# A change to a kernel

A Trainium2 kernel in raw Bass. Each change is traced through the code before it is run; then its result is given, and at the end why.

## The inputs

From the reference program:

~~~python
kernel_name = 'mk_hybrid_d1_jaxref_r8_3efc69'
~~~

The reference program's inputs, by name, type and shape:

~~~text
L0_attn_a_x: float32 [16, 256, 128]
L0_attn_a_Wq: float32 [128, 128]
L0_attn_a_bq: float32 [128]
L0_attn_a_Wk: float32 [128, 128]
L0_attn_a_bk: float32 [128]
L0_attn_a_Wv: float32 [128, 128]
L0_attn_a_bv: float32 [128]
L0_attn_a_Wo: float32 [128, 128]
L0_attn_a_bo: float32 [128]
L0_attn_a_nrope_freq: float32 [1]
L0_attn_b_attn_w: float32 [384, 128]
L0_attn_b_attn_b: float32 [384]
L0_attn_b_out_w: float32 [128, 128]
L0_attn_b_out_b: float32 [128]
L0_ffn_w1_w: float32 [512, 128]
L0_ffn_w1_s: float32 [512]
L0_ffn_w2_w: float32 [512, 128]
L0_ffn_w2_s: float32 [512]
L0_ffn_h1_w: float32 [512, 512]
L0_ffn_h1_s: float32 [512]
L0_ffn_h2_w: float32 [512, 512]
L0_ffn_h2_s: float32 [512]
L0_ffn_w3_w: float32 [128, 512]
L0_ffn_w3_s: float32 [128]
~~~

## The kernel

This version passes the check below. Parts that the changes do not touch are left out, as marked.

~~~python
from contextlib import ExitStack
import concourse.bass as bass
import numpy as np
from concourse import mybir
F32 = mybir.dt.float32
F32R = mybir.dt.float32r
BF16 = mybir.dt.bfloat16
I32 = mybir.dt.int32
ALU = mybir.AluOpType
ACT = mybir.ActivationFunctionType
AX = mybir.AxisListType
P = 128
B, T, E = 16, 256, 128
SEQS = 2
TOK = SEQS * T
TILES = TOK // P
BLOCKS = B * T // TOK
HID = 512
KC = HID // P
WCOLS = 2 * HID + 2 * KC * HID + KC * E
HA, DA = 2, 64
# ... lines 22 to 28 left out
GROUPS = 4
QUART = P // GROUPS
# ... lines 31 to 39 left out
class Block:
    def __init__(self, pair, odd):
        self.pair, self.odd = pair, odd
        self.t = 2 * pair + odd
    def after(self, n):
        return Block(self.pair + (self.odd + n) // 2, (self.odd + n) % 2)
class Stage:
    def __init__(self, **parts):
        self.parts = parts
    def __getitem__(self, name):
        return self.parts[name]
def is_block(b, t):
    return isinstance(b.t, int) and b.t == t
def build(nc, io):
    ctx = ExitStack()
    with ctx:
        scope = [ctx]
        def sb(name, shape, dt=F32):
            return scope[-1].enter_context(nc.sbuf_tensor(name, shape, dt))
        def sem(name):
            return ctx.enter_context(nc.semaphore(name))
        banks5 = ctx.enter_context(nc.psum_tensor("banks5", [P, 5, 512], F32))
# ... lines 62 to 101 left out
        class Norm:
# ... lines 103 to 134 left out
            def pe(self, pe, b, bank):
                pe.wait_ge(self.xn, TILES * (b.t + 1))
                for s in range(TILES):
                    last = nc.tensor.transpose(bank[:, s * P:(s + 1) * P], xn[:, s, :], ident[:, :])
# ... lines 139 to 141 left out
        def mm(out, lhsT, rhs, start=True, stop=True):
            return nc.tensor.matmul(out, lhsT, rhs, start=start, stop=stop)
        def project(bank, w, xT):
            return mm(bank[:, :], w, xT)
        def token_major(bank, xT, w):
            for s in range(TILES):
                last = mm(bank[:, s * P:(s + 1) * P], xT[:, s * P:(s + 1) * P], w)
# ... lines 149 to 151 left out
        def wait(engine, semaphore, value):
            if not isinstance(value, int) or value > 0:
                engine.wait_ge(semaphore, value)
        LAST = BLOCKS - 1
        FIRST_BLOCK, SECOND_BLOCK = Block(0, 0), Block(0, 1)
        LAST_BLOCK = Block(BLOCKS // 2 - 1, 1)
        def run_inner(engine, body):
            last = BLOCKS // 2 - 1
# ... lines 160 to 170 left out
        o_dram = nc.dram_tensor("b_o_dram", (GROUPS, P, TOK), F32)
# ... lines 172 to 194 left out
        def attention_a(link):
# ... lines 196 to 237 left out
            s_nm = sem("a_negative_max")
            s_ex = sem("a_exponentials")
# ... lines 240 to 247 left out
            s_done = sem("a_x_updated")
# ... lines 249 to 252 left out
            UNITS = SEQS * HA
# ... lines 254 to 290 left out
            def pe_T(pe, n):
# ... lines 292 to 311 left out
            def pe_scores(pe, b, s):
# ... lines 313 to 315 left out
                for qt in range(2):
                    for h in range(HA):
                        at = slice(DA * h, DA * (h + 1))
                        last = mm(score[:, h, qt * T:(qt + 1) * T],
# ... lines 320 to 322 left out
            def pe_probT(pe, b, s, h):
                pe.wait_ge(s_no[h], SEQS * b.t + s + 1)
                wait(pe, s_pc[h], SEQS * b.t + s)
                for kc in range(2):
                    for qt in range(2):
                        last = nc.tensor.transpose(pT_bank[h][:, kc * T + qt * P:kc * T + (qt + 1) * P],
                                                   prob[s][:, h, qt, kc * P:(kc + 1) * P], ident[:, :])
                last.then_inc(s_pt[h], 1)
            def pe_pv(pe, b, s):
# ... lines 332 to 336 left out
                for kc in range(2):
                    for h in range(HA):
                        at = slice(DA * h, DA * (h + 1))
                        last = mm(o_bank[at, s * T:(s + 1) * T], v[b.odd][:, 2 * s + kc, at], probT[h][:, kc, :],
                                  start=kc == 0, stop=kc == 1)
                last.then_inc(s_pv, 1)
            def pe_out(pe, b, bank=y_bank):
                pe.wait_ge(s_oc, b.t + 1)
                token_major(bank, oT, wA[:, WO, :]).then_inc(s_y, 1)
            def pe_body(pe, b, before, one, two):
                n1, n2 = b.after(1), b.after(2)
                if one:
                    pe_proj(pe, n1, "k")
                pe_scores(pe, b, 1)
                if one:
                    pe_proj(pe, n1, "kr")
                for h in range(HA):
                    pe_probT(pe, b, 0, h)
                if before:
                    pe_out(pe, b.after(-1))
                pe_pv(pe, b, 0)
                if one:
                    pe_proj(pe, n1, "v")
                if two:
                    pe_T(pe, n2)
                if one:
                    pe_scores(pe, n1, 0)
                for h in (1, 0):
                    pe_probT(pe, b, 1, h)
                if two:
                    pe_proj(pe, n2, "q")
                    pe_proj(pe, n2, "qr")
                pe_pv(pe, b, 1)
# ... lines 370 to 409 left out
            def act_exp(act, b, s):
                act.wait_ge(s_nm, SEQS * b.t + s + 1)
                for h in range(HA):
                    wait(act, s_pt[h], SEQS * (b.t - 1) + s + 1)
                    for qt in range(2):
                        last = nc.scalar.activation(prob[s][:, h, qt, :], score[:, h, qt * T:(qt + 1) * T], ACT.Exp,
# ... lines 416 to 423 left out
            def act_normalise(act, b, s):
                act.wait_ge(s_in_, SEQS * b.t + s + 1)
                act.wait_ge(s_ex, UNITS * b.t + HA * (s + 1))
                for qt in range(2):
                    last = nc.scalar.activation(prob[s][:, 1, qt, :], prob[s][:, 1, qt, :], ACT.Copy,
                                                scale=inv[s][:, 1, qt:qt + 1])
                last.then_inc(s_no[1], 1)
            def act_out(act, b):
                act.wait_ge(s_pv, SEQS * (b.t + 1))
                wait(act, s_y, b.t)
# ... lines 434 to 476 left out
            def dve_rope(dve, n, which):
                t = n.t
                k = which in ("k", "kr")
                if which in ("q", "k"):
                    dve.wait_ge(s_k if k else s_q, t + 1)
                    dve.wait_ge(s_ro, 2 * t + k)
                    nc.vector.scalar_tensor_tensor(
                        out=as_seqs(straight[:, :]), in0=as_seqs(misc[1][:, :]), scalar=col("bk" if k else "bq"),
                        in1=C[:, :].unsqueeze(1).to_broadcast([P, SEQS, T]), op0=ALU.add, op1=ALU.mult).then_inc(s_st, 1)
                else:
                    dve.wait_ge(s_kr if k else s_qr, t + 1)
                    nc.vector.scalar_tensor_tensor(
                        out=as_seqs(turned[:, :]), in0=as_seqs(misc[0][:, :]), scalar=col("bkr" if k else "bqr"),
                        in1=S[:, :].unsqueeze(1).to_broadcast([P, SEQS, T]), op0=ALU.add, op1=ALU.mult).then_inc(s_tu, 1)
            def dve_v(dve, n):
                dve.wait_ge(s_v, n.t + 1)
                nc.vector.tensor_tensor(v[n.odd][:, :, :], tiles_of(misc[1]), row4("bv"), ALU.add).then_inc(s_vr, 1)
            def dve_max(dve, b, s):
# ... lines 495 to 498 left out
                nc.vector.tensor_scalar_mul(nm[s][:, :, :], mx[s][:, :, :], -SCALE_A).then_inc(s_nm, 1)
            def dve_inverse(dve, b, s):
                dve.wait_ge(s_ex, UNITS * b.t + HA * (s + 1))
                nc.vector.reciprocal(inv[s][:, :, :], total[s][:, :, :]).then_inc(s_in_, 1)
            def dve_normalise(dve, b, s):
                dve.wait_ge(s_in_, SEQS * b.t + s + 1)
                for qt in range(2):
                    last = nc.vector.tensor_scalar_mul(prob[s][:, 0, qt, :], prob[s][:, 0, qt, :],
                                                       inv[s][:, 0, qt:qt + 1])
                last.then_inc(s_no[0], 1)
            def dve_update(dve, b, bank=y_bank):
                dve.wait_ge(s_y, b.t + 1)
                dve.wait_ge(s_bo, b.t + 1)
                nc.vector.tensor_tensor(xblk(b.t), tiles_of(bank), xblk(b.t), ALU.add).then_inc(s_done, 1)
# ... lines 513 to 575 left out
            def pool_rope(pool, n, k):
                pool.wait_ge(s_st, 2 * n.t + k + 1)
                pool.wait_ge(s_tu, 2 * n.t + k + 1)
                nc.gpsimd.tensor_tensor((kT if k else qT)[n.odd][:, :], straight[:, :], turned[:, :],
                                        ALU.add).then_inc(s_ro, 1)
            def pool_body(pool, b, before, one, two):
                nc.gpsimd.tensor_tensor(xblk(b.t), xblk(b.t), row4("bo"), ALU.add).then_inc(s_bo, 1)
# ... lines 583 to 591 left out
            def pool_program(pool):
# ... lines 593 to 603 left out
                nc.gpsimd.tensor_tensor(xblk(LAST), xblk(LAST), row4("bo"), ALU.add).then_inc(s_bo, 1)
# ... lines 605 to 610 left out
        ffn = {}
        GENERAL = ((0, 0), (0, 1), (1, 0))
        WHOLE = ((0, 0), (0, 1))
        def ffn_weights():
# ... lines 615 to 621 left out
            sc = sb("f_scales", [P, 2, KC])
# ... lines 623 to 642 left out
            def act_piece(act, b):
                act.wait_ge(s_w[b.odd], 16 * (b.pair + 1))
# ... lines 645 to 650 left out
            def dve_piece(dve, b):
                dve.wait_ge(s_lo, b.t + 1)
                nc.vector.tensor_scalar(stage[:, b.odd, :], wlo[:, bass.ds(piece * b.t, piece)].bitcast(F32), 0.0, None,
                                        ALU.not_equal, ALU.add, accum_out=some[:, bass.ds(b.t, 1)]).then_inc(s_sm, 1)
            def dve_scales(dve):
                dve.wait_ge(s_in, 32)
                s1, s2 = COLS["s1"][0], COLS["s2"][0]
                nc.vector.tensor_scalar_mul(sc[:, 0, :], cols[:, s1:s1 + KC], 0.5).then_inc(s_sc, 1)
                dve.wait_ge(s_sc, 1)
                nc.vector.tensor_tensor(sc[:, 1, :], sc[:, 0, :], cols[:, s2:s2 + KC], ALU.mult).then_inc(s_sc, 1)
# ... lines 661 to 667 left out
            def pe_total(pe):
                pe.wait_ge(s_cnt, 1)
                pe.wait_ge(s_sc, 3)
                mm(banks[1][0:1, 0:1], some_row[:, :], ones[:, :]).then_inc(s_all, 1)
# ... lines 672 to 678 left out
        def feed_forward(layer, link):
            F = layer
# ... lines 681 to 685 left out
            th, uu, hf, gf, yT, sc = (ffn[k] for k in ("th", "u", "hf", "gf", "yT", "sc"))
            t_bank = banks[0]
            a_bank, b_bank = [banks[1], banks[3]], [banks[2], banks[4]]
# ... lines 689 to 692 left out
            s_ab = sem(f"{F}_gate_products")
            s_th = sem(f"{F}_tanh")
            s_u = sem(f"{F}_gate")
            s_hf = [sem(f"{F}_hidden{i}") for i in range(2)]
# ... lines 697 to 705 left out
            s_done = sem(f"{F}_x_updated")
            def product(out, w, x, kcs, sl, parts):
                terms = [(w[i][:, kc, sl], x[j][kc]) for kc in range(kcs) for i, j in parts]
# ... lines 709 to 725 stand in the diff
                w = ffn["h2" if second else "h1"]
                ready = s_glo if second else s_hlo
                for c in range(KC):
                    pe.wait_ge(s_ghi[c % 2], 4 * t + 2 * second + c // 2)
                    for kc in range(KC):
                        if c == 0:
                            pe.wait_ge(ready[kc % 2], (4 * t if second else 2 * t) + kc // 2 + 1)
                        for n, (i, j) in enumerate(parts):
                            last = mm(z_bank[c % 2], w[i][:, kc, c * P:(c + 1) * P], x[j][:, kc, :],
                                      start=kc == 0 and n == 0, stop=kc == KC - 1 and n == len(parts) - 1)
                    last.then_inc(s_z, 1)
                    if beside:
                        beside(c)
            def pe_down(pe, b, parts):
                t = b.t
                for slot in range(2):
                    pe.wait_ge(s_glo[slot], 4 * t + 4)
                x = [[part[:, kc, :] for kc in range(KC)] for part in (g2hi, g2lo)]
                product(y_bank, ffn["w3"], x, KC, slice(0, E), parts).then_inc(s_y, 1)
            def pe_yT(pe, b):
                pe.wait_ge(s_ys, b.t + 1)
                for s in range(TILES):
                    last = nc.tensor.transpose(y_bank[:, s * P:(s + 1) * P], yT[:, s * P:(s + 1) * P], ident[:, :])
                last.then_inc(s_yt, 1)
            def pe_T(pe, n):
                norm.pe(pe, n, t_bank)
            def pe_blocks(pe, parts):
                prev, nxt = link["prev"], link["next"]
                def body(pe, b, before, one, two):
# ... lines 755 to 772 left out
                    if before:
                        if not one:
                            pe.wait_ge(s_done, b.t - 1)
                        pe_down(pe, b.after(-1), parts)
# ... lines 777 to 780 left out
            def pe_tail(pe, parts, at):
                if at == 0:
                    pe.wait_ge(s_done, LAST)
                    pe_down(pe, LAST_BLOCK, parts)
                else:
                    pe_yT(pe, LAST_BLOCK)
# ... lines 787 to 796 stand in the diff
                act.wait_ge(s_z, 2 * KC * b.t + KC * second + c + 1)
                act.wait_ge(s_glo[c % 2], 4 * b.t + 2 * second + c // 2)
                scale = col("h2s" if second else "h1s", c)
                nc.scalar.activation(gf[c % 2][:, :], z_bank[c % 2], ACT.Gelu, scale=scale).then_inc(s_gf, 1)
                nc.scalar.activation(hi[:, c, :], z_bank[c % 2], ACT.Gelu, scale=scale).then_inc(s_ghi[c % 2], 1)
            def act_body(act, b, before, one, two):
                nxt = link["next"]
                n1, n2 = b.after(1), b.after(2)
                for c in range(KC):
                    act_gelu(act, b, False, c)
                    if one:
                        act_tanh(act, n1, c)
# ... lines 809 to 818 left out
            def act_down(act, b):
                act.wait_ge(s_y, b.t + 1)
                wait(act, s_yt, b.t)
# ... lines 822 to 827 left out
            def act_tail(act):
                act_down(act, LAST_BLOCK)
            def dve_xlo(dve, n):
# ... lines 831 to 844 stand in the diff
            def dve_down(dve, b):
                dve.wait_ge(s_yt, b.t + 1)
                nc.vector.tensor_tensor(xblk(b.t), tiles_of(y_bank), xblk(b.t), ALU.add).then_inc(s_done, 1)
            def dve_body(dve, b, before, one, two):
                prev, nxt = link["prev"], link["next"]
                n1, n2 = b.after(1), b.after(2)
                for c in range(KC):
                    if nxt:
                        nxt["dve_front"](dve, b, "first", c)
                    if one:
                        dve_gate(dve, n1, c)
                    if is_block(b, 0):
# ... lines 857 to 875 left out
            def pool_hlo(pool, n, c):
# ... lines 877 to 903 left out
            return Stage(done=s_done, norm=norm, products=s_z, hi_written=s_ghi, gates_read=s_hf, split_written=s_xlo,
                         pe_T=pe_T, pe_gate=pe_gate, pe_blocks=pe_blocks, pe_tail=pe_tail, act_xhi=act_xhi,
                         act_tanh=act_tanh, act=act_program, act_tail=act_tail, dve_xlo=dve_xlo, dve_gate=dve_gate,
                         dve=dve_program, dve_tail=dve_tail, pool_hlo=pool_hlo, pool=pool_program)
        def attention_b(link):
            WQ, WK, WV, WO = range(4)
            REP = 2 * DB
            PAIRS, HALVES = 2, 2
            qs, ks = h_split
# ... lines 913 to 915 left out
            mx = [sb(f"b_max{i}", [P, SEQS, 2, GROUPS, PAIRS]) for i in range(HALVES)]
            nmT = [sb(f"b_negative_max{i}", [2 * GROUPS, TOK], F32R) for i in range(HALVES)]
            o_sb = sb("b_o", [P, GROUPS, TOK])
            oT = sb("b_oT", [P, TOK])
            den = sb("b_den", [P, TOK])
            inv = sb("b_inv", [P, TOK])
            oTn = sb("b_oTn", [P, TOK])
# ... lines 923 to 928 stand in the diff
            s_xT = sem("b_xnT_ready")
            s_q, s_k, s_v = sem("b_q_product"), sem("b_k_product"), sem("b_v_product")
            s_hi, s_lo, s_vr = sem("b_hi_ready"), sem("b_lo_ready"), sem("b_v_ready")
            s_st = [sem(f"b_rows_stored{i}") for i in range(2)]
            s_ld = [[sem(f"b_rows_loaded{half}_{i}") for i in range(2)] for half in range(HALVES)]
            s_p1 = sem("b_first_scores")
            s_red = sem("b_segments_reduced")
            s_mx = sem("b_max_ready")
            s_mt = sem("b_max_transposed")
            s_nm = sem("b_negative_max_ready")
            s_ml = [[sem(f"b_max_rows_loaded{half}_{i}") for i in range(2)] for half in range(HALVES)]
            s_p2 = sem("b_second_scores")
            s_ex = sem("b_exponentials")
# ... lines 942 to 944 left out
            s_oc = sem("b_output_copied")
            s_os = sem("b_output_stored")
            s_inv = sem("b_inverse_denominator")
            s_ol = sem("b_output_loaded")
            s_on = sem("b_output_normalised")
            s_y = sem("b_projected")
            s_bo = sem("b_bias_added_to_x")
            s_done = sem("b_x_updated")
            STEPS = SEQS * GROUPS
# ... lines 954 to 960 stand in the diff
                return n // SEQS, n % SEQS
            def rows_of(j):
                return slice(QUART * j, QUART * (j + 1))
            def pe_T(pe, n):
# ... lines 965 to 973 left out
            def pe_out(pe, b):
                pe.wait_ge(s_on, b.t + 2)
                token_major(misc, oTn, wB[:, WO, :]).then_inc(s_y, 1)
            def pe_first(pe, m, n):
                g, s = group(n)
                if n % HALF == 0:
                    pe.wait_ge(s_ld[n // HALF][m.odd], LOADS * (m.pair + 1))
                at = s * T
                q, k = qs[m.odd], ks[m.odd]
                for p in range(PAIRS):
                    wait(pe, s_red, UNITS * m.t + PAIRS * n + p - 1)
                    for j in (2 * p, 2 * p + 1):
                        out = first_pass[:, j, 0:3 * P].rearrange("p (c k) -> p c k", c=3)
                        mm(out[:, 0:3:2, :], ident_b[:, :], mask[:, 0:2, :], start=True, stop=False)
                for c, (qt, kt) in enumerate(((0, 0), (1, 0), (1, 1))):
                    for j in range(GROUPS):
                        last = mm(first_pass[:, j, c * P:(c + 1) * P], q[rows_of(j), g, at + qt * P:at + (qt + 1) * P],
                                  k[rows_of(j), g, at + kt * P:at + (kt + 1) * P], start=False, stop=c == 2)
                last.then_inc(s_p1, 1)
            def pe_maxT(pe, m, half):
                pe.wait_ge(s_mx, 2 * (HALVES * m.t + half + 1))
                for s in range(SEQS):
                    for qt in range(2):
                        tile = 2 * s + qt
# ... lines 998 to 1013 stand in the diff
                g, s = group(n)
                pe.wait_ge(s_ms, UNITS * b.t + PAIRS * (n + 1))
                if s == 0:
                    wait(pe, s_oc, GROUPS * b.t + g)
                if n == 0:
                    pe.wait_ge(s_vr, b.t + 1)
                for kc in range(2):
                    for j in range(GROUPS):
                        pr = prob[n % 2][:, j // 2, :, j % 2, :]
                        last = mm(o_bank[QUART * j:QUART * j + REP, s * T + kc * P:(s + 1) * T],
                                  va[b.odd][:, 2 * s + kc, g * GROUPS + j, :],
                                  pr[:, 1:2, :] if kc else pr[:, 0:3:2, :], start=kc == 0, stop=kc == 1)
                last.then_inc(s_pv, 1)
            def pe_step(pe, b, n, before, one, two, parts=None):
                prev, nxt = link["prev"], link["next"]
                n1, n2 = b.after(1), b.after(2)
                if n % HALF == 0:
                    pe.wait_ge(s_ml[n // HALF][b.odd], 16 * (b.pair + 1))
                if is_block(b, 0) and n == 0:
                    for slot in range(2):
                        pe.wait_ge(prev["hi_written"][slot], 4 * BLOCKS)
# ... lines 1035 to 1040 left out
                if is_block(b, 0) and n == 1:
                    pe.wait_ge(prev["done"], BLOCKS)
                if n:
                    pe_values(pe, b, n - 1)
                if n == MAX1_AT:
                    pe.wait_ge(s_nm, HALVES * b.t + 1)
# ... lines 1047 to 1049 left out
                if two and n == T_AT:
                    pe.wait_ge(s_nm, HALVES * (b.t + 1))
                    pe_T(pe, n2)
# ... lines 1053 to 1056 left out
                if one and n == V_AT:
                    if two:
                        pe.wait_ge(s_lo, 2 * (b.t + 3))
                    else:
                        pe.wait_ge(s_nm, HALVES * (b.t + 1))
                    pe_v(pe, n1)
# ... lines 1063 to 1083 stand in the diff
                pe_values(pe, b, STEPS - 1)
            def pe_front(pe, b, at, c):
                if is_block(b, LAST - 1):
                    if at == "first" and c == 0:
                        pe.wait_ge(s_wB, 16)
                        pe.wait_ge(link["prev"]["split_written"], BLOCKS)
                        pe_T(pe, FIRST_BLOCK)
# ... lines 1091 to 1100 left out
                    if at == "second" and c == 1:
                        pe_q(pe, SECOND_BLOCK)
                    if at == "second" and c == 2:
                        pe_k(pe, SECOND_BLOCK)
                if is_block(b, LAST):
                    if at == "first" and c == 0:
                        pe.wait_ge(s_cp, 4)
                        for slot in range(2):
                            pe.wait_ge(link["prev"]["gates_read"][slot], 2 * BLOCKS)
                    pe_first(pe, FIRST_BLOCK, c if at == "first" else HALF + c)
                    if at == "second" and c == 1:
                        pe.wait_ge(s_lo, 4)
                        pe_maxT(pe, FIRST_BLOCK, 0)
            def pe_begin(pe, parts):
                pe.wait_ge(s_c, 2)
# ... lines 1116 to 1127 stand in the diff
                    pe_out(pe, LAST_BLOCK)
            def act_xT(act, n):
                act.wait_ge(norm.read, n.t + 1)
                nc.scalar.activation(xnT[n.odd][:, :], misc[:, :], ACT.Copy).then_inc(s_xT, 1)
            def act_hi(act, n, k):
                act.wait_ge(s_k if k else s_q, n.t + 1)
                wait(act, s_st[1 - n.odd], STORES * (n.pair + n.odd))
                nc.scalar.activation(split["k_hi" if k else "q_hi"][:, :], misc[:, :], ACT.Identity,
                                     bias=col("bk_b" if k else "bq_b")).then_inc(s_hi, 1)
            def act_exp(act, b, n, p):
                act.wait_ge(s_p2, UNITS * b.t + PAIRS * n + p + 1)
# ... lines 1139 to 1145 stand in the diff
                if g == 0:
                    wait(act, s_os, 16 * b.t)
                nc.scalar.activation(o_sb[:, g, :], o_bank[:, :], ACT.Copy).then_inc(s_oc, 1)
            def act_max(act, m, half):
                act.wait_ge(s_mt, HALVES * m.t + half + 1)
                wait(act, s_ml[half][1 - m.odd], 16 * (m.pair + m.odd))
                nc.scalar.activation(nmT[half][:, :], misc[0:2 * GROUPS, :], ACT.Copy, scale=-1.0).then_inc(s_nm, 1)
                act.wait_ge(s_nm, HALVES * m.t + half + 1)
                act.wait_ge(s_p1, STEPS * m.t + HALF * (half + 1))
                act.dma_start(qs[m.odd][3 * DB::QUART, 2 * half:2 * half + 2, :].bitcast(F32), nmT[half][:, :].bitcast(F32))\
                    .then_inc(s_ml[half][m.odd], 16)
            def act_body(act, b, before, one, two):
                prev, nxt = link["prev"], link["next"]
                n1, n2 = b.after(1), b.after(2)
                for n in range(STEPS):
                    for p in range(PAIRS):
                        act_exp(act, b, n, p)
                    if is_block(b, 0) and n == 0:
# ... lines 1164 to 1172 left out
                    if two and n == K_AT:
                        act_hi(act, n2, 1)
                    if one and n == MAX0_AT:
                        act_max(act, n1, 0)
# ... lines 1177 to 1184 stand in the diff
            def act_front(act, b, at, c):
                if is_block(b, LAST - 1) and c < 3:
                    n = FIRST_BLOCK if at == "first" else SECOND_BLOCK
# ... lines 1188 to 1191 left out
                if is_block(b, LAST) and (at, c) == ("second", 2):
                    act_max(act, FIRST_BLOCK, 0)
            def act_program(act):
                nc.scalar.preload_act_table(ACT.Exp)
# ... lines 1196 to 1204 left out
            def dve_v(dve, n):
                dve.wait_ge(s_v, n.t + 1)
                nc.vector.tensor_tensor(
                    va[n.odd][:, :, :, 0:DB], misc[:, :].rearrange("p (s h d) -> p s h d", s=TILES, h=HB),
                    row4("bv_b").rearrange("p s (h d) -> p s h d", h=HB), ALU.add).then_inc(s_vr, 1)
            def dve_first(dve, m, n):
                g, s = group(n)
                dve.wait_ge(s_p1, STEPS * m.t + n + 1)
                for p in range(PAIRS):
                    nc.vector.reduce_max(seg[:, g, s, 2 * p:2 * p + 2, :],
                                         first_pass[:, 2 * p:2 * p + 2, 0:3 * P].rearrange("p b (c k) -> p b c k", c=3),
                                         AX.X).then_inc(s_red, 1)
            def dve_max(dve, m, half):
                dve.wait_ge(s_red, UNITS * m.t + UNITS // HALVES * (half + 1))
                wait(dve, s_mt, HALVES * (m.t - 1) + half + 1)
# ... lines 1220 to 1224 left out
            def dve_inverse(dve, b, half):
                if half == 0:
                    dve.wait_ge(s_ol, 32 * (b.t + 1))
                at = slice(half * T, (half + 1) * T)
                nc.vector.reciprocal(inv[:, at], den[:, at]).then_inc(s_inv, 1)
            def dve_down(dve, b):
                dve.wait_ge(s_y, b.t + 1)
                dve.wait_ge(s_bo, b.t + 1)
                nc.vector.tensor_tensor(xblk(b.t), tiles_of(misc), xblk(b.t), ALU.add).then_inc(s_done, 1)
            def dve_body(dve, b, before, one, two):
                prev, nxt = link["prev"], link["next"]
                n1, n2 = b.after(1), b.after(2)
                dve_max(dve, b, 1)
                for n in range(STEPS):
                    if two and n == 0:
                        norm.dve_stats(dve, n2)
                    if two and n == Q_AT + 1:
                        dve_lo(dve, n2, 0)
                    if two and n == K_AT + 1:
# ... lines 1244 to 1250 stand in the diff
                    if is_block(b, 0) and n == 0:
                        prev["dve_tail"](dve)
                    if two and n == T_AT - 1:
# ... lines 1254 to 1273 stand in the diff
                    norm.dve_stats(dve, FIRST_BLOCK)
                if is_block(b, LAST - 1) and at == "first":
                    if c == 0:
                        link["prev"]["norm"].dve_free(dve)
# ... lines 1278 to 1281 left out
                    if c == 3:
                        dve_lo(dve, FIRST_BLOCK, 1)
                        norm.dve_stats(dve, SECOND_BLOCK)
                if is_block(b, LAST - 1) and at == "second":
# ... lines 1286 to 1301 left out
            def dve_tail(dve, c):
# ... lines 1303 to 1305 left out
                if c == KC:
                    dve_down(dve, LAST_BLOCK)
            def pool_mask(pool, b, n, p):
                pr = prob[n % 2][:, p, 0:2, :, :].rearrange("p c b q -> p (c b) q")
                pool.wait_ge(s_ex, UNITS * b.t + PAIRS * n + p + 1)
# ... lines 1311 to 1313 left out
            def pool_normalise(pool, b):
                pool.wait_ge(s_inv, HALVES * (b.t + 1))
                nc.gpsimd.tensor_tensor(oTn[:, :], oT[:, :], inv[:, :], ALU.mult).then_inc(s_on, 1)
            def pool_bias(pool, b):
                pool.wait_ge(link["prev"]["done"], b.t + 1)
                pool.wait_ge(norm.xn, TILES * (b.t + 1))
                nc.gpsimd.tensor_tensor(xblk(b.t), xblk(b.t), row4("bo_b"), ALU.add).then_inc(s_bo, 1)
# ... lines 1321 to 1340 stand in the diff
                if is_block(b, LAST - 1) and c == 0:
                    norm.pool(pool, SECOND_BLOCK)
            def pool_program(pool):
# ... lines 1344 to 1347 left out
            def pool_tail(pool, c):
                if c == 0:
                    pool_bias(pool, LAST_BLOCK)
                if c == 1:
                    pool_normalise(pool, LAST_BLOCK)
# ... lines 1353 to 1358 left out
            def sp_rows(sp, n, v, fresh):
                if not fresh:
                    for half in range(HALVES):
                        sp.wait_ge(s_ld[half][n.odd], v["loaded"])
# ... lines 1363 to 1368 left out
                if fresh:
                    sp.wait_ge(link["prev"]["products"], 2 * KC * (LAST - 1 + n.odd) + KC)
                for half in range(HALVES):
                    if not fresh:
                        sp.wait_ge(s_p2, v["used"][half])
                    g = 2 * half
                    heads = slice(g * GROUPS, (g + 2) * GROUPS)
                    for rows, dram in ((qs, q_dram), (ks, k_dram)):
                        sp.dma_start(rows[n.odd][:, g:g + 2, :].bitcast(F32),
                                     dram[n.odd].ap()[heads].rearrange("(g j) c d t -> (j c d) g t", g=2))\
                            .then_inc(s_ld[half][n.odd], 16)
            def out_values(sp, b):
                return {"copied": value(sp, GROUPS * (b.t + 1)), "stored": value(sp, 16 * (b.t + 1)),
                        "read": value(sp, b.t + 1)}
            def sp_out(sp, b, v):
                sp.wait_ge(s_oc, v["copied"])
                sp.dma_start(o_dram.ap().rearrange("g p t -> p g t"), o_sb[:, :, :]).then_inc(s_os, 16)
                sp.wait_ge(s_os, v["stored"])
                sp.wait_ge(s_on, v["read"])
                view = o_dram.ap().rearrange("g (j r) t -> (g j) r t", r=QUART)
                sp.dma_start(oT[:, :], view[:, 0:DB, :]).then_inc(s_ol, 16)
                sp.dma_start(den[:, :], view[:, DB:REP, :]).then_inc(s_ol, 16)
            def sp_body(sp, b, before, one, two):
                out_at = out_values(sp, b.after(-1)) if before else None
                rows_at = rows_values(sp, b.after(2)) if two else None
                if before:
                    sp_out(sp, b.after(-1), out_at)
                if two:
                    sp_rows(sp, b.after(2), rows_at, False)
            def sp_program(sp):
                sp.wait_ge(s_i, 16 * 4)
                for n in (FIRST_BLOCK, SECOND_BLOCK):
# ... lines 1401 to 1432 left out
        attention_second = attention_b(links[2])
        ffn_second = feed_forward("f2", links[3])
        order = (attention_first, ffn_first, attention_second, ffn_second)
        for at, link in enumerate(links):
# ... lines 1437 to 1439 left out
        def sp_store(sp):
# ... lines 1441 to 1444 left out
            sp.wait_ge(s_out, 16 * BLOCKS)
        def pe_either(pe, program):
            pe.wait_ge(ffn["s_lo"], ffn["n"])
            pe.wait_ge(ffn["s_flag"], 1)
            with pe.If(pe.value_load(ffn["flag"][0:1, 0:1], min_val=0, max_val=P * WCOLS) > 0):
                program(GENERAL)
            with pe.Else():
                program(WHOLE)
# ... lines 1453 to 1467 left out
        def _(dve):
            attention_first["dve_tables"](dve)
            ffn["dve_scales"](dve)
# ... lines 1471 to 1479 left out
        @block.tensor
        def _(pe):
            def from_first_attention(parts):
# ... lines 1483 to 1497 stand in the diff
    A = lambda n: a["L0_attn_a_" + n]
    Bn = lambda n: a["L0_attn_b_" + n]
    Fn = lambda n: a["L0_ffn_" + n]
    swap = np.arange(E).reshape(HA, 4, HALF_A // 2)[:, [0, 1, 3, 2]].reshape(E)
    io = {"x": A("x").reshape(B * T, E)}
    io["wA"] = np.concatenate([A("Wq"), A("Wq")[:, swap], A("Wk"), A("Wk")[:, swap], A("Wv"), A("Wo")], 1)
    chunks = lambda w: w.reshape(-1, P, w.shape[1]).transpose(1, 0, 2).reshape(P, -1)
    io["wF"] = np.concatenate([chunks(Fn(n).T) for n in ("w1_w", "w2_w", "h1_w", "h2_w", "w3_w")], 1)
    qkv = Bn("attn_w").reshape(HB, 3, DB, E).transpose(1, 0, 2, 3).reshape(3, HB * DB, E)
    io["wB"] = np.concatenate([qkv[0].T, qkv[1].T, qkv[2].T, Bn("out_w").T], 1)
    qkv_b = Bn("attn_b").reshape(HB, 3, DB).transpose(1, 0, 2).reshape(3, HB * DB)
    per = lambda v: v.reshape(KC, P).T
# ... lines 1510 to 1532 left out
~~~

## The check

Each version is built for the chip and then run in the instruction-level simulator with its race detector on. The run must end, and the outputs must be finite and agree with the reference within bounds. A version can fail by a data race, a semaphore race, a deadlock, NaN or inf, wrong values, a read of memory that it has not written, or a refusal by the build. The simulator fills memory that was never written with NaN and refuses most reads of bytes that still belong to an earlier tile. The race detector takes semaphore waits and drains, with what follows from them, as order. Queue order serves between TensorE's matmuls and transposes, except in the row-tile case below; on another engine it does not order a compute instruction's write after an earlier compute instruction's read, whatever the distance. It also counts as data races, when nothing orders them, two engines on one PSUM bank and 32-partition quadrant, reads included; two matmuls from different row tiles of one tiling mode into one bank and quadrant; and two Pool instructions in which different Q7 cores both read or both write the same 16 partitions, the cores being counted from each operand's start partition. A wait on an engine's compute instruction covers its earlier compute instructions. Most reads of SBUF or PSUM bytes last written under another tensor's name are refused, padding included.

## Change 1, to the kernel above

~~~diff
--- before.py
+++ after.py
@@ -709,17 +709,20 @@
                 for n, (l, r) in enumerate(terms):
                     last = mm(out, l, r, start=n == 0, stop=n == len(terms) - 1)
                 return last
-            def pe_gate(pe, n, c, parts):
+            def pe_gate(pe, n, c, parts, pair=None):
                 t = n.t
+                slot = c % 2 if pair is None else pair
                 if c == 0:
                     pe.wait_ge(s_xlo, t + 1)
                     pe.wait_ge(s_xhi, t + 1)
                 x = [[xhi[n.odd]], [xlo[n.odd]]]
-                if c >= 2:
+                if pair is not None and c:
+                    pe.wait_ge(s_hf[(c - 1) % 2], 2 * t + (c - 1) // 2 + 1)
+                elif c >= 2:
                     pe.wait_ge(s_hf[c % 2], 2 * t + c // 2)
                 sl = slice(c * P, (c + 1) * P)
-                product(a_bank[c % 2][:, :], ffn["w1"], x, 1, sl, parts)
-                product(b_bank[c % 2][:, :], ffn["w2"], x, 1, sl, parts).then_inc(s_ab, 1)
+                product(a_bank[slot][:, :], ffn["w1"], x, 1, sl, parts)
+                product(b_bank[slot][:, :], ffn["w2"], x, 1, sl, parts).then_inc(s_ab, 1)
             def pe_hidden(pe, b, second, parts, beside=None):
                 t = b.t
                 x = (g1hi, g1lo) if second else (hhi[b.odd], hlo[b.odd])
@@ -787,10 +790,11 @@
             def act_xhi(act, n):
                 act.wait_ge(norm.read, n.t + 1)
                 nc.scalar.activation(xhi[n.odd], t_bank[:, :], ACT.Copy).then_inc(s_xhi, 1)
-            def act_tanh(act, n, c):
+            def act_tanh(act, n, c, pair=None):
+                slot = c % 2 if pair is None else pair
                 act.wait_ge(s_ab, KC * n.t + c + 1)
                 act.wait_ge(s_hf[c % 2], 2 * n.t + c // 2)
-                nc.scalar.activation(th[c % 2][:, :], a_bank[c % 2][:, :], ACT.Tanh,
+                nc.scalar.activation(th[c % 2][:, :], a_bank[slot][:, :], ACT.Tanh,
                                      scale=sc[:, 0, c:c + 1]).then_inc(s_th, 1)
             def act_gelu(act, b, second, c):
                 hi = g2hi if second else g1hi
@@ -831,14 +835,15 @@
                 dve.wait_ge(s_xhi, n.t + 1)
                 nc.vector.tensor_tensor(xlo[n.odd], t_bank[:, :], xhi[n.odd].bitcast(F32),
                                         ALU.subtract).then_inc(s_xlo, 1)
-            def dve_gate(dve, n, c):
+            def dve_gate(dve, n, c, pair=None):
                 t, slot = n.t, c % 2
+                a, b = ((bank[slot if pair is None else pair]) for bank in (a_bank, b_bank))
                 dve.wait_ge(s_th, KC * t + c + 1)
                 nc.vector.scalar_tensor_tensor(out=uu[slot][:, :], in0=th[slot][:, :], scalar=1.0,
-                                               in1=a_bank[slot][:, :], op0=ALU.add, op1=ALU.mult).then_inc(s_u, 1)
+                                               in1=a[:, :], op0=ALU.add, op1=ALU.mult).then_inc(s_u, 1)
                 dve.wait_ge(s_u, KC * t + c + 1)
                 dve.wait_ge(s_hlo[slot], 2 * t + c // 2)
-                nc.vector.scalar_tensor_tensor(out=hf[slot][:, :], in0=b_bank[slot][:, :], scalar=sc[:, 1, c:c + 1],
+                nc.vector.scalar_tensor_tensor(out=hf[slot][:, :], in0=b[:, :], scalar=sc[:, 1, c:c + 1],
                                                in1=uu[slot][:, :], op0=ALU.mult, op1=ALU.mult).then_inc(s_hf[slot], 1)
                 dve.wait_ge(s_hf[slot], 2 * t + c // 2 + 1)
                 nc.vector.tensor_copy(hhi[n.odd][:, c, :], hf[slot][:, :]).then_inc(s_hhi, 1)
@@ -923,6 +928,7 @@
             misc = banks[0]
             first_pass = banks5[:, 1:5, :]
             second_pass = banks3[:, 0:2, :]
+            second_spare = banks5[:, 1:3, :]
             o_bank = banks3[:, 2, :]
             norm = Norm("b")
             s_c = sem("b_buffers_filled")
@@ -954,7 +960,8 @@
             UNITS = STEPS * PAIRS
             HALF = STEPS // HALVES
             MAX1_AT, T_AT, Q_AT, K_AT, V_AT, MAX0_AT, OUT_AT = 0, 1, 2, 3, 4, 5, 6
-            GATE_AT = 2
+            GATE_AT = {3: 0, 5: 1, 6: 2, 7: 3}
+            HEAD_PAIR = 1
             LOADS = 16 * 2
             STORES = 16 * 6
             def group(n):
@@ -998,16 +1005,24 @@
                         last = nc.tensor.transpose(misc[0:2 * GROUPS, tile * P:(tile + 1) * P],
                                                    mx[half][:, s, qt, :, :], ident[:, :])
                 last.then_inc(s_mt, 1)
+            def second_banks(b, p):
+                return second_spare if p and is_block(b, LAST) else second_pass
             def pe_second(pe, b, n, p):
                 g, s = group(n)
-                wait(pe, s_ex, UNITS * b.t + PAIRS * n + p)
+                if is_block(b, LAST):
+                    if (n, p) == (0, 1):
+                        pe.wait_ge(s_red, UNITS * BLOCKS)
+                    pe.wait_ge(s_ex, UNITS * b.t + max(PAIRS * n + p - 1, 0))
+                else:
+                    wait(pe, s_ex, UNITS * b.t + PAIRS * n + p)
                 at = s * T
                 heads = ((0, 2 * p), (1, 2 * p + 1))
+                banks2 = second_banks(b, p)
                 for i, j in heads:
-                    out = second_pass[:, i, 0:3 * P].rearrange("p (c q) -> p c q", c=3)
+                    out = banks2[:, i, 0:3 * P].rearrange("p (c q) -> p c q", c=3)
                     mm(out[:, 0:3:2, :], ks[b.odd][rows_of(j), g, at:at + P], qs[b.odd][rows_of(j), g, at:at + T])
                 for i, j in heads:
-                    last = mm(second_pass[:, i, P:2 * P], ks[b.odd][rows_of(j), g, at + P:at + T],
+                    last = mm(banks2[:, i, P:2 * P], ks[b.odd][rows_of(j), g, at + P:at + T],
                               qs[b.odd][rows_of(j), g, at + P:at + T])
                 last.then_inc(s_p2, 1)
             def pe_values(pe, b, n):
@@ -1063,21 +1078,14 @@
                 if one and n == MAX0_AT:
                     pe.wait_ge(s_vr, b.t + 2)
                     pe_maxT(pe, n1, 0)
+                if before and one and n == OUT_AT:
+                    pe.wait_ge(s_nm, HALVES * (b.t + 1) + 1)
+                    pe_out(pe, b.after(-1))
                 if not one and n == T_AT:
                     pe.wait_ge(s_nm, HALVES * BLOCKS)
                     nxt["pe_T"](pe, FIRST_BLOCK)
-                if not one and GATE_AT <= n < GATE_AT + KC:
-                    pe.wait_ge(s_red, UNITS * BLOCKS)
-                    nxt["pe_gate"](pe, FIRST_BLOCK, n - GATE_AT, parts)
-                if before and n == OUT_AT:
-                    if one:
-                        pe.wait_ge(s_nm, HALVES * (b.t + 1) + 1)
-                    else:
-                        pe.wait_ge(nxt["split_written"], 1)
-                    pe_out(pe, b.after(-1))
-                if not one and n == STEPS - 1:
-                    pe.wait_ge(s_done, LAST)
-                    nxt["pe_T"](pe, SECOND_BLOCK)
+                if not one and n in GATE_AT:
+                    nxt["pe_gate"](pe, FIRST_BLOCK, GATE_AT[n], parts, HEAD_PAIR)
             def pe_body(pe, b, before, one, two, parts=None):
                 for n in range(STEPS):
                     pe_step(pe, b, n, before, one, two, parts)
@@ -1116,12 +1124,13 @@
                 pe_body(pe, FIRST_BLOCK, False, True, True, parts)
             def pe_program(pe):
                 run_inner(pe, pe_body)
-                for n in range(GATE_AT):
-                    pe_step(pe, LAST_BLOCK, n, True, False, False)
             def pe_last(pe, parts):
-                for n in range(GATE_AT, STEPS):
-                    pe_step(pe, LAST_BLOCK, n, True, False, False, parts)
-                pe_values(pe, LAST_BLOCK, STEPS - 1)
+                nxt = link["next"]
+                pe_body(pe, LAST_BLOCK, True, False, False, parts)
+                pe.wait_ge(nxt["split_written"], 1)
+                pe_out(pe, LAST_BLOCK.after(-1))
+                pe.wait_ge(s_done, LAST)
+                nxt["pe_T"](pe, SECOND_BLOCK)
             def pe_tail(pe, at, c):
                 if (at, c) == ("second", KC - 1):
                     pe.wait_ge(link["next"]["split_written"], 3)
@@ -1139,7 +1148,7 @@
                 if p == 0:
                     wait(act, s_pv, STEPS * b.t + n - 1)
                 nc.scalar.activation(prob[n % 2][:, p, :, :, :],
-                                     second_pass[:, :, 0:3 * P].rearrange("p b (c q) -> p c b q", c=3), ACT.Exp,
+                                     second_banks(b, p)[:, :, 0:3 * P].rearrange("p b (c q) -> p c b q", c=3), ACT.Exp,
                                      scale=SCALE_B).then_inc(s_ex, 1)
             def act_out(act, b, g):
                 act.wait_ge(s_pv, STEPS * b.t + SEQS * (g + 1))
@@ -1177,8 +1186,8 @@
                     if not one and n == T_AT:
                         act.wait_ge(s_pv, STEPS * LAST)
                         nxt["act_xhi"](act, FIRST_BLOCK)
-                    if not one and GATE_AT <= n < GATE_AT + KC:
-                        nxt["act_tanh"](act, FIRST_BLOCK, n - GATE_AT)
+                    if not one and n in GATE_AT:
+                        nxt["act_tanh"](act, FIRST_BLOCK, GATE_AT[n], HEAD_PAIR)
                 act_out(act, b, GROUPS - 1)
                 if not one:
                     nxt["act_xhi"](act, SECOND_BLOCK)
@@ -1244,7 +1253,7 @@
                         dve_lo(dve, n2, 1)
                     if one and n == V_AT + 1:
                         dve_v(dve, n1)
-                    if before and n == OUT_AT + 1:
+                    if one and before and n == OUT_AT + 1:
                         dve_down(dve, b.after(-1))
                     if one:
                         dve_first(dve, n1, n)
@@ -1254,20 +1263,24 @@
                         norm.dve_apply(dve, n2, False)
                     if one and n == MAX0_AT - 1:
                         dve_max(dve, n1, 0)
-                    if not one and n == 0:
+                    if one and not two and n == OUT_AT:
                         nxt["norm"].dve_stats(dve, FIRST_BLOCK)
+                    if one and not two and n == STEPS - 1:
                         norm.dve_free(dve)
                         nxt["norm"].dve_apply(dve, FIRST_BLOCK, True)
                     if not one and n == T_AT:
                         nxt["dve_xlo"](dve, FIRST_BLOCK)
                         nxt["norm"].dve_stats(dve, SECOND_BLOCK)
-                    if not one and GATE_AT <= n < GATE_AT + KC:
-                        nxt["dve_gate"](dve, FIRST_BLOCK, n - GATE_AT)
-                    if before and n in (OUT_AT - 2, OUT_AT - 1):
+                    if not one and n in GATE_AT:
+                        nxt["dve_gate"](dve, FIRST_BLOCK, GATE_AT[n], HEAD_PAIR)
+                    if one and before and n in (OUT_AT - 2, OUT_AT - 1):
                         dve_inverse(dve, b.after(-1), n - (OUT_AT - 2))
-                    if not one and n == OUT_AT:
+                    if not one and n == 4:
                         nxt["norm"].dve_apply(dve, SECOND_BLOCK, False)
                 if not one:
+                    for half in range(HALVES):
+                        dve_inverse(dve, b.after(-1), half)
+                    dve_down(dve, b.after(-1))
                     nxt["dve_xlo"](dve, SECOND_BLOCK)
             def dve_front(dve, b, at, c):
                 if is_block(b, LAST - 2) and at == "second":
@@ -1321,20 +1334,22 @@
             def pool_body(pool, b, before, one, two):
                 nxt = link["next"]
                 for n in range(STEPS):
-                    if before and n == OUT_AT:
+                    if one and before and n == OUT_AT:
                         pool_normalise(pool, b.after(-1))
                     pool_mask(pool, b, n, 0)
                     if two and n == 0:
                         norm.pool(pool, b.after(2))
-                    if not one and n == 0:
+                    if one and not two and n == OUT_AT:
                         nxt["norm"].pool(pool, FIRST_BLOCK)
                     pool_mask(pool, b, n, 1)
                     if not one and n == T_AT:
                         nxt["norm"].pool(pool, SECOND_BLOCK)
-                    if not one and GATE_AT <= n < GATE_AT + KC:
-                        nxt["pool_hlo"](pool, FIRST_BLOCK, n - GATE_AT)
+                    if not one and n in GATE_AT:
+                        nxt["pool_hlo"](pool, FIRST_BLOCK, GATE_AT[n])
                     if before and n == 4:
                         pool_bias(pool, b.after(-1))
+                if not one:
+                    pool_normalise(pool, b.after(-1))
             def pool_front(pool, b, c):
                 if is_block(b, LAST - 2) and c == KC - 1:
                     norm.pool(pool, FIRST_BLOCK)
@@ -1483,15 +1498,13 @@
                 attention_first["pe_last"](pe, parts)
                 ffn_first["pe_blocks"](pe, parts)
                 attention_second["pe_begin"](pe, parts)
-            def from_second_attention(parts):
+                attention_second["pe"](pe)
                 attention_second["pe_last"](pe, parts)
                 ffn_second["pe_blocks"](pe, parts)
                 for at in range(2):
                     ffn_second["pe_tail"](pe, parts, at)
             attention_first["pe"](pe)
             pe_either(pe, from_first_attention)
-            attention_second["pe"](pe)
-            pe_either(pe, from_second_attention)
 def host_layout(d):
     f = np.float32
     a = {k: np.asarray(v) for k, v in d.items()}
~~~

### Trace

1. Hunks in order.
- `pe_gate`, `act_tanh`, `dve_gate`: new `pair` picks the bank pair. With `pair`, PE waits `s_hf` of product c-1.
- `second_spare = banks5[:, 1:3, :]`: new name for banks 1 and 2.
- `GATE_AT` becomes {3:0, 5:1, 6:2, 7:3}; `HEAD_PAIR = 1`, so banks 3 and 4.
- `pe_second`: for LAST, p=1 goes to the spare pair, with looser `s_ex` and one `s_red` wait.
- `pe_step`, `pe_last`: output projection of block 6 and `pe_T(SECOND_BLOCK)` move behind the loop.
- `act_exp`: reads `second_banks(b, p)`.
- DVE and Pool: next norm's first block moves into block 6; block 6's inverse, normalise and down move to the end of block 7.
- PE top level: one `pe_either` in place of two.

2. Constants: BLOCKS=8, LAST=7, STEPS=8, PAIRS=2, UNITS=16, KC=4. Banks: `misc`/`t_bank` 0; `first_pass` 1..4; gate pair 0 = (1,2), pair 1 = (3,4); `second_pass` and `o_bank` in `banks3`. The spare (1,2) and head pair (3,4) are disjoint.

3. Is reuse of second-pass banks covered? With u=2n+p, PE waits `s_ex` >= 112+max(u-1,0). Unit u overwrites the banks of u-2, whose exp makes the count 112+u-1. u=2 waits 113, u=9 waits 120, u=15 waits 126: exact. u=0 waits 112, all of block 6. u=1 meets `first_pass` data instead and waits `s_red` >= 128; `dve_first` gives 16 per block over 8 blocks, the last at step 7 of block 6. ACT and PE both choose by `is_block(b, LAST)`, and `LAST_BLOCK` has an int t, so they agree.

4. Row tiles: p=0 uses j=0,1 and p=1 uses j=2,3. In block 7 each bank sees one row tile only: `second_pass` bank i has j=i, the spare has j=2+i. The entry from block 6 (j=2,3 in `second_pass`) is closed by `s_ex` >= 112, and `first_pass` by `s_red`. No cross-row-tile pair remains.

5. `prob`: exp (n,0) waits `s_pv` >= 56+n-1, values n-2 done; n=5 waits 60. (n,1) follows on ACT behind the same wait. The values still wait `s_ms`. An earlier second product touches only PSUM, so `prob` is unaffected.

6. Gates on banks 3,4. The removed wait is `s_red` 128; PE already took it at (0,1), before step 3. c=0 waits `s_xlo`, `s_xhi` >= 1. c=1 waits `s_hf[0]`>=1, c=2 `s_hf[1]`>=1, c=3 `s_hf[0]`>=2. The `s_hf` increment sits on the instruction that reads b; the read of a is an earlier DVE instruction, and tanh's read precedes through `s_th`. All readers are closed.

7. Can those waits close a cycle? DVE c=2 needs `s_hlo[0]`>=1, from Pool step 3; c=3 needs `s_hlo[1]`>=1, from Pool step 5. PE step 7 needs DVE c=2, which needs tanh c=2 at ACT step 6, whose exps PE issued earlier. Pool step 3 needs the exps of step 3 and DVE c=0. Every edge points backwards. tanh c=2 waits `s_hf[0]`>=1, which c=0 gives.

8. Hand-over to ffn SECOND_BLOCK: its c=0 gate takes banks 1,2 with no `s_hf` wait. The spare's last reader is exp (7,1); PE's `pe_values(7)` waits `s_ms` >= 128, which follows it. Banks 3,4 for c=1: `s_xlo` >= 2 comes from DVE behind FIRST_BLOCK's gate c=3, and that gate waited on its tanh. Closed too.

9. Bank 0 in block 7: transpose of maxima at step 0, `s_nm` >= 16 before `pe_T(FIRST_BLOCK)` at step 1, `split_written` >= 1 before `pe_out(6)`, `s_done` >= 7 before `pe_T(SECOND_BLOCK)`. DVE's xlo follows ACT's xhi, so the first covers both readers. In block 6 the `s_nm` >= 13 wait before `pe_out` is kept.

10. The tail order: DVE ends its loop, inverts block 6 twice (`s_ol` >= 224), `s_inv` reaches 14; Pool's `pool_normalise` follows its loop; PE projects; DVE's down, with `s_bo` >= 7 from Pool step 4, gives `s_done` 7; PE transposes; xlo. ACT's `act_out(b, 3)` needs `s_pv` 64, issued ahead of all that. SP loads `den` and `oT` for block 7 only after `s_on` has block 6's normalise, by `sp.wait_ge(s_on, v["read"])`. `pe_out` asks for t+2 where SP asks for t+1 for the preceding read: consistent with one starting increment, whose line is left out. `o_sb` for block 7 waits `s_os` 112, which needs no inverse. No cycle.

11. Next norm's first block in block 6. The attention norm's last block is handled at b=5 (`two`), so `dve_free` at step 7 has its readers already issued. Stats at DVE 6, Pool at step 6 after mask (6,0), apply at DVE 7: Pool's step 6 needs `s_inv` from DVE 4 and 5, and exp (6,0), neither behind DVE 7. x of block 0 was finished blocks ago; the Norm body, with its own waits, is left out. The apply for SECOND_BLOCK at step 4 follows Pool step 1 and PE's transpose at step 1.

12. Aliasing: `qs, ks = h_split`. FIRST_BLOCK gates write the even slot of the split buffers while block 7 reads odd ones; block 6's readers lie before PE's gate c=0 through `s_ab`. The gates moved later, so other overlaps only relax.

13. Is the merged `pe_either` sound? `attention_second["pe"](pe)` now traces in both branches, loop included. It keeps no Python state, and the ffn block programs were already traced inside the branches. `run_inner`'s body is left out. `pe_body` accepts `parts`, None from `run_inner`; only block 0's step 0 and `not one` steps use it, and `run_inner` runs neither. The unpacking of two banks in `dve_gate` gives two values. The other engines have no branch to match.

14. The riskiest new access is the write of unit (0,1) to banks 1,2, closed by `pe.wait_ge(s_red, UNITS * BLOCKS)`; next the head pair, closed by the `s_hf[(c - 1) % 2]` wait. No fault is found; what remains is the unseen Norm body and the loop inside the branch. Forecast: the version passes.

Verdict before the run: it passes the check (chance of passing: 82 in 100).

### Result

The version failed with a data race.

~~~text
RaceCondition: Single-core race (core 0)
WRITE(b_o_dram) without proper synchronization with prior op READ(b_o_dram) that updates b_output_loaded to 208, but this WRITE only waited on b_output_loaded >= 192. Both are SDMA packets (numbered per (queue, engine) ring, over the whole run, in the order their producers registered them): prior is packets on HWDGE queue of SP (qSPDynamicHW) engines 0,1,2,3,4,5,6,7,8,9,10,11,12,13,14,15 (#116 on engine 0); current is packets on HWDGE queue of SP (qSPDynamicHW) engines 0,1,2,3,4,5,6,7,8,9,10,11,12,13,14,15 (#118 on engine 0): the two DMAs spray these bytes over their engines differently (or th [cut]
Prior Instruction I-284 :  SP DMACopy wait:S[b_output_normalised]>=7 out=[dt.float32@b_oT_set:[[512, 128], [1, 1], [1, 512]]] in=[dt.float32@b_o_dram_set:[[16384, 16], [512, 8], [1, 512]]] queue=qSPDynamicHW mode=Copy oob_is_err=True cce_op=AluOpType.bypass single_packet=False ant_dge_precooked=False  update:S[b_output_loaded]+=16
Current Instruction I-287 :  SP DMACopy wait:S[b_output_copied]>=32 out=[dt.float32@b_o_dram_set:[[512, 128], [65536, 4], [1, 512]]] in=[dt.float32@b_o_set:[[2048, 128], [512, 4], [1, 512]]] queue=qSPDynamicHW mode=Copy oob_is_err=True cce_op=AluOpType.bypass single_packet=False ant_dge_precooked=True  update:S[b_output_stored]+=16
~~~

## Trying a fix

The prior read is block 6's `oT` load: its own wait is `b_output_normalised` >= 7 = `b.t + 1`, and it raises `b_output_loaded` from 192 to 208; the `den` load makes 224. The current write is block 7's store, waiting `s_oc` >= 32; its order covers loads only to 192. The message is cut. Before, PE ran `pe_out` of block 6 at step 6. Its `s_on` >= 8 followed `pool_normalise`, `s_inv` and `dve_inverse`'s `s_ol` >= 224, so later values, `s_pv` and block 7's last `s_oc` inherited both loads. Moving `pe_out` behind the loop removed that path; `s_os` covers only the earlier store. The store needs `s_ol` >= 32 * 7. ACT's first output copy can supply it: SP already waits for that copy. `den`'s read has the same gap.

~~~diff
--- before.py
+++ after.py
@@ -1155,4 +1155,5 @@
                 if g == 0:
                     wait(act, s_os, 16 * b.t)
+                    wait(act, s_ol, 32 * b.t)
                 nc.scalar.activation(o_sb[:, g, :], o_bank[:, :], ACT.Copy).then_inc(s_oc, 1)
             def act_max(act, m, half):
~~~

For block 7, ACT waits for 224 before raising `s_oc`, so SP's store follows both loads. Block 6's loads need only its store and block 5's normalise from block 6's Pool loop, so no cycle appears. Block 7's load increments follow this wait. `oTn` reuse is still held by DVE waiting `s_y` >= 7 before block 7's inverse. A later fault in the hand-over to ffn, through lines not printed, is the main risk. Chance of passing: 82 in 100.

The patched version passed the check.

The run confirms that ordering both block 6 loads before block 7's store clears the race; the patched version was not run on a chip. It cures the fault but adds more order than needed: in every block from 1 on, the first output copy waits for the previous block's loads, though only the store must. `sp_out`, before its first `dma_start`, was a narrower place. The calls of `act_out` for groups 0 to 2 and SP's calls for block 7 stand in left-out lines, so that the added wait closes no cycle rests on the run as well as on the printed code.

The cause says that moving `pe_out` "removed that path". True, but a second path ran through `pool_normalise` and Pool's later masks, so that move alone did not expose the store.

## Why change 1 failed

A DMA write must be ordered after earlier reads of its bytes. Within one ring, that is one queue of one DMA engine, a later packet's write comes after an earlier packet's read; here, as the message says before its cut, the two DMAs spray the bytes over their engines differently. The Trainium skill's page on DMA bandwidth and descriptors says that nothing orders DMAs across the 16 engines and that the completion semaphore is the order available. Before the change, Pool's `pool_normalise` ahead of step 6's masks also protected the store, likely through `s_ms`, whose increment stands in left-out lines; the change moved that normalise behind the loop as well. On a chip the store could overwrite rows still being read.

The trace in hindsight. Step 10 is where the fault was missed. It listed the moved inverse and normalise, checked the next load of `oT` and `den` against `s_on`, and checked the reuse of `o_sb` against `s_os` 112, "which needs no inverse". It treated that independence only as proof that no cycle exists.

The DRAM buffer in `sp_out` was never visited: the store rewrites the single `o_dram` that the two earlier loads read, and `s_on` is awaited only after it. Step 10's own remark that `act_out` group 3 is "issued ahead of all that" was the fault in plain view. Step 14's "No fault is found" inherits the omission. The patched version puts the missing wait into `act_out`, under `g == 0`.

Step 9 also has a wrong figure, unrelated to the race: in block 6 the wait before `pe_out` is `s_nm` >= HALVES * 7 + 1 = 15, not 13, which is block 5's value. The recounted figures in steps 3, 5, 6 and 7 stand.

To carry over. When a change moves a consumer of a DMA load later, check what else relied on its completion wait, in particular the next DMA write to the load's DRAM source, which issue on the same queue orders only where the read and the write fall in one ring.
